# A change to a kernel

A Trainium2 kernel in raw Bass. Each change is traced through the code before it is run; then its result is given, and at the end why.

## The inputs

From the reference program:

~~~python
kernel_name = 'mk_prb_d1_jaxref_r8_b3a478'
_drawn_inputs = setup_inputs
def setup_inputs(seed: int=0):
    np.random.seed(seed)
    _w = jnp.asarray
    def _L0_attn_setup():
        import jax, jax.numpy as jnp
        import numpy as np
        B, N, D_MODEL, H, D_HEAD = (1, 256, 128, 16, 64)
        A0, A1, LIM = (1.0, 1.0, 1.0)
        def _fastmax_causal_p1(q, k, v):
            qn = jnp.max(jnp.linalg.norm(q, axis=-1), axis=-1)[..., None, None]
            kn = jnp.max(jnp.linalg.norm(k, axis=-1), axis=-1)[..., None, None]
            q = LIM * q / qn
            k = LIM * k / kn
            n = q.shape[2]
            kv = jnp.cumsum(k[..., :, None] * v[..., None, :], axis=2)
            num = A0 * jnp.cumsum(v, axis=2) + A1 * jnp.einsum('bhnd,bhnde->bhne', q, kv)
            ksum = jnp.cumsum(k, axis=2)
            den = A0 * jnp.arange(1, n + 1, dtype=q.dtype) + A1 * jnp.einsum('bhnd,bhnd->bhn', q, ksum)
            return num / den[..., None]
        key = jax.random.key(seed)
        ks = jax.random.split(key, 6)
        s = 1.0 / np.sqrt(D_MODEL).astype(np.float32)
        return {'X': jax.random.normal(ks[0], (B, N, D_MODEL), jnp.float32), 'Wq': jax.random.normal(ks[1], (H * D_HEAD, D_MODEL), jnp.float32) * s, 'Wk': jax.random.normal(ks[2], (H * D_HEAD, D_MODEL), jnp.float32) * s, 'Wv': jax.random.normal(ks[3], (H * D_HEAD, D_MODEL), jnp.float32) * s, 'Wo': jax.random.normal(ks[4], (D_MODEL, H * D_HEAD), jnp.float32) * s, 'bo': jnp.zeros((D_MODEL,), jnp.float32)}
    _L0_attn_in = _L0_attn_setup()
    def _L0_ffn_setup():
        import jax, jax.numpy as jnp
        import numpy as np
        NUM_EXPERTS = 8
        TOP_K = 2
        B, T, D, F = (4, 256, 128, 352)
        key = jax.random.key(seed)
        ks = jax.random.split(key, 5)
        return {'x': jax.random.normal(ks[0], (B, T, D), dtype=jnp.float32), 'router_w': jax.random.normal(ks[1], (D, NUM_EXPERTS), dtype=jnp.float32) * 0.02, 'gate_proj': jax.random.normal(ks[2], (NUM_EXPERTS, D, F), dtype=jnp.float32) * 0.02, 'up_proj': jax.random.normal(ks[3], (NUM_EXPERTS, D, F), dtype=jnp.float32) * 0.02, 'down_proj': jax.random.normal(ks[4], (NUM_EXPERTS, F, D), dtype=jnp.float32) * 0.02}
    _L0_ffn_in = _L0_ffn_setup()
    _d = {'L0_attn_X': _L0_attn_in['X'], 'L0_attn_Wq': _L0_attn_in['Wq'], 'L0_attn_Wk': _L0_attn_in['Wk'], 'L0_attn_Wv': _L0_attn_in['Wv'], 'L0_attn_Wo': _L0_attn_in['Wo'], 'L0_attn_bo': _L0_attn_in['bo'], 'L0_ffn_router_w': _L0_ffn_in['router_w'], 'L0_ffn_gate_proj': _L0_ffn_in['gate_proj'], 'L0_ffn_up_proj': _L0_ffn_in['up_proj'], 'L0_ffn_down_proj': _L0_ffn_in['down_proj']}
    _x0 = _d['L0_attn_X']
    _d['L0_attn_X'] = jax.random.normal(jax.random.fold_in(jax.random.key(seed), 1), (8, 1024, 128), dtype=_x0.dtype)
    del _x0
    return _d
def setup_inputs(seed=0):
    import zlib
    import numpy as np
    out = dict(_drawn_inputs(seed))
    spreads = {'L0_attn_bo': (0.0, 0.42)}
    factors = {'L0_ffn_router_w': 8.0,
     'L0_ffn_gate_proj': 8.0,
     'L0_ffn_up_proj': 8.0,
     'L0_ffn_down_proj': 8.0,
     'L0_attn_Wq': 8.0,
     'L0_attn_Wk': 8.0}
    for name, (base, spread) in spreads.items():
        noise = np.random.default_rng([zlib.crc32(name.encode()), seed]).standard_normal(out[name].shape)
        drawn = base * np.exp(spread * noise) if base else spread * noise
        out[name] = jnp.asarray(drawn.astype(out[name].dtype))
    for name, factor in factors.items():
        out[name] = (out[name] * factor).astype(out[name].dtype)
    return out
~~~

## The kernel

This version passes the check below. Parts that the changes do not touch are left out, as marked.

~~~python
import numpy as np
import concourse.bass as bass
from concourse import mybir
from contextlib import ExitStack
B, N, D = 8, 1024, 128
H, DH = 16, 64
E, F = 8, 352
P = 128
C = B * N // P
CB = N // P
HP = H // 2
NCP = CB // 2
# ... lines 13 to 26 stand in the diff
XR = 2 * CB
NB = 8
PIECES = [(b, 0, CB) for b in range(B - 1)] + [(B - 1, 0, CB // 2), (B - 1, CB // 2, CB)]
EPS = 1e-5
def build(nc, x, wkq, wv, wo, bo, rw, gate_up_w, down_head, down_tail, out):
    f32, f32r, bf16 = mybir.dt.float32, mybir.dt.float32r, mybir.dt.bfloat16
    i32 = mybir.dt.int32
    ALU, ACT, AX = mybir.AluOpType, mybir.ActivationFunctionType, mybir.AxisListType
    xs_d = nc.dram_tensor("sorted_tokens", (SLOTS, ROW), f32, kind="Internal").ap()
    ys_d = nc.dram_tensor("expert_rows", (K2 * B * N + SPARE * P, D), f32, kind="Internal").ap()
    ctx = ExitStack()
    with ctx:
        at = [nc.sbuf_base]
        def place(name, shape, dt=f32, size=4):
            n = size
            for d in shape[1:]:
                n *= d
            t = nc.alloc_sbuf_tensor_at(name, shape, dt, offset=at[0])
            at[0] += -(-n // 32) * 32
            return t
        at[0] = -(-at[0] // 32) * 32
        xa = place("xa", [P, C, D])
        ident = place("ident", [P, P])
        WoT = place("WoT", [P, HP, D])
        bob = place("bob", [P, D])
        causal = place("causal", [P, DH])
        before, ones = place("before", [P, P], bf16, 2), place("ones", [P, P], bf16, 2)
        nsel, psel = place("nsel", [P, 32]), place("psel", [P, P])
        fmask, floor = place("fmask", [P, 4]), place("floor", [P, 1])
        negf = place("negf", [P, 2])
# ... lines 57 to 63 stand in the diff
        onesf = place("onesf", [P, SUB])
        tile_e, tile_r = place("tile_e", [P, TILES + 3], i32), place("tile_r", [P, TILES + 3], i32)
        bns, mv = place("bns", [P, CB, 6]), place("mv", [P, CB, 2])
        tv, tr, tt = place("tv", [P, CB]), place("tr", [P, CB]), place("tt", [P, CB])
        L, L2, eqw = place("L", [P, 2, CB, E]), place("L2", [P, CB, E]), place("eqw", [P, CB, E])
        oh = place("oh", [P, K2, CB, E])
# ... lines 70 to 82 left out
        cvec = place("cvec", [P, HP])
        cntf = place("cntf", [P, 2])
        VC = place("VC", [P, 2, HP, V1], bf16, 2)
        sel = place("sel", [P, SUB, DH], bf16, 2)
        over_w = at[0]
        Wh, Wl = place("Wh", [P, 2 * H * DH], f32r), place("Wl", [P, 2 * H * DH], f32r)
# ... lines 89 to 94 stand in the diff
        xn = place("xn", [P, XR, ROW])
        shared = at[0]
        ks = place("ks", [P, NCP, HP, 2 * P])
        qs = place("qs", [P, NCP, HP, 2 * P])
        over_v = at[0]
        vaug = place("vaug", [P, 2, 2, HP, V1])
        A_at = at[0]
        A = place("A", [P, 2, 2, HP, DH])
# ... lines 103 to 105 left out
        num_at = at[0]
        num = place("num", [P, HP, 2, DH])
        numT = place("numT", [P, HP, P])
        yv = place("yv", [P, HP, DH])
        rden = place("rden", [P, 2, 2, 4])
        end_att = at[0]
        at[0] = over_w
        gu = place("gu", [P, E, 2, F])
        assert at[0] <= over_x
# ... lines 115 to 134 stand in the diff
        ge = place("ge", [P, TILES + 2, E])
        iot = place("iot", [P, TILES + 2])
        tef = place("tef", [P, TILES + 2])
        rowf = place("rowf", [P, TILES + 2])
        assert at[0] <= shared + 4 * 2 * P * HP * 2
        at[0] = shared + 4 * 2 * P * HP * NCP
# ... lines 141 to 146 stand in the diff
        end4 = at[0]
        assert max(end_att, end4) <= nc.sbuf_usable_end, (end_att, end4, nc.sbuf_usable_end)
        bank = [ctx.enter_context(nc.psum_tensor(f"bank{n}", [P, 512], f32)) for n in range(NB)]
        sems = {}
        def sem(name):
            sems[name] = ctx.enter_context(nc.semaphore(name))
            return sems[name]
        s_pass = sem("s_pass")
        x_in, w_in = [sem(f"x_in{n}") for n in range(B)], [sem(f"w_in{n}") for n in range(5)]
        s_pool, s_const, s_late = sem("s_pool"), sem("s_const"), sem("s_late")
        s_chain, s_bs, s_stat, s_sqrt, s_rs = sem("s_chain"), sem("s_bs"), sem("s_stat"), sem("s_sqrt"), sem("s_rs")
        s_wh, s_wl, s_wrl, s_wvh, s_wvl = sem("s_wh"), sem("s_wl"), sem("s_wrl"), sem("s_wvh"), sem("s_wvl")
        z_tail = sem("z_tail")
        n_xn = sem("n_xn")
        a_x, a_l, a_f, a_n, a_vc, a_c, a_r, a_KT, a_S, a_D, a_I, a_N, a_V, a_T, a_O = (
            sem(f"a_{n}") for n in ("x", "l", "f", "n", "vc", "c", "r", "KT", "S", "D", "I", "N", "V", "T", "O"))
        e_xh, e_xs, e_L, e_f, e_sq, e_mx, e_xsr, e_vcf, e_vc, e_R, e_c, e_rk, e_kn, e_A, e_st, e_rd, e_num, e_v, e_nT, e_y = (
            sem(f"e_{n}") for n in ("xh", "xs", "L", "f", "sq", "mx", "xsr", "vcf", "vc", "R", "c", "rk", "kn", "A", "st",
                                    "rd", "num", "v", "nT", "y"))
        e_n1 = sem("e_n1")
        s_mx, s_croot, s_mm, s_exp, s_rows = sem("s_mx"), sem("s_croot"), sem("s_mm"), sem("s_exp"), sem("s_rows")
        e_q0, e_q, r_slot, r_pad = sem("e_q0"), sem("e_q"), sem("r_slot"), sem("r_pad")
        c_m = [sem("c_m0"), sem("c_m1")]
# ... lines 170 to 180 stand in the diff
        def ev(n, c, k=0):
            return n * (c + AHEAD) + k + 1
# ... lines 183 to 190 stand in the diff
            return 3 if b < B - 1 else 1
        def uses_x(G):
# ... lines 193 to 281 left out
        def pbank(*job):
            return bank[AT[job] % NB]
# ... lines 284 to 309 left out
        def _(sp):
            sp.dma_start(xa[:, 0:CB, :], x[0]).then_inc(x_in[0], 16)
            sp.dma_start(wraw[:, 0:H * DH], wkq[:, 0:H * DH]).then_inc(w_in[0], 16)
            sp.dma_start(wraw[:, H * DH:2 * H * DH], wkq[:, H * DH:2 * H * DH]).then_inc(w_in[1], 16)
            sp.dma_start(rwf[:], rw).then_inc(w_in[2], 16)
            sp.dma_start(xa[:, CB:2 * CB, :], x[1]).then_inc(x_in[1], 16)
            sp.dma_start(wvraw[:], wv).then_inc(w_in[3], 16)
            sp.dma_start(WoT[:], wo).then_inc(w_in[4], 16)
            sp.dma_start(bob[:], bo.rearrange("(a d) -> a d", a=1).broadcast_to([P, D])).then_inc(w_in[4], 16)
            for n in range(2, B):
                sp.dma_start(xa[:, n * CB:(n + 1) * CB, :], x[n]).then_inc(x_in[n], 16)
            sp.wait_ge(s_blank, 2)
            sp.dma_start(xs_d[E * CAP:SLOTS, :].rearrange("(t p) d -> p t d", p=P), blank[:]).then_inc(z_tail, 16)
            sp.wait_ge(a_n, 2 * B * NCP)
            for n in range(E):
# ... lines 325 to 331 stand in the diff
            sp.dma_start(dn[0:F - 2 * P, 2], down_tail).then_inc(f_dn, 16)
# ... lines 333 to 357 stand in the diff
                for k in range(K2):
                    rows = ys_d[(b + B * k) * N:(b + B * k + 1) * N, :].rearrange("(p c) d -> p c d", p=P)
                    sp.dma_start(er[:, b % OB, k, lo:hi], rows[:, lo:hi, :]).then_inc(o_in[n], 16)
            for s in range(OB):
                sp.wait_ge(o_out[s], 16 * sum(b % OB == s for b, lo, hi in PIECES))
        @block.gpsimd
        def _(pool):
            pool.memset(ident[:], 0.0).then_inc(s_pool, 1)
            pool.wait_ge(s_pool, 1)
            pool.affine_select(out=ident[:], in_=ident[:], compare_op=ALU.not_equal, fill=1.0,
                               base=0, pattern=[[-1, P]], channel_multiplier=1).then_inc(s_const, 1)
            pool.wait_ge(s_wl, 2)
            for t, v in ((blank[:], 0.0), (psel[:], 0.0), (sel[:], 0.0), (tri[:], 1.0), (before[:], 1.0), (ones[:], 1.0),
                         (onesf[:], 1.0), (first[:], 1.0),
# ... lines 372 to 378 stand in the diff
            pool.affine_select(out=before[:], in_=before[:], compare_op=ALU.is_gt, fill=0.0,
                               base=0, pattern=[[1, P]], channel_multiplier=-1).then_inc(s_late, 1)
            pool.iota(ord8[:], pattern=[[-1, E]], base=E, channel_multiplier=0,
                      allow_small_or_imprecise_dtypes=True).then_inc(s_late, 1)
            pool.iota(run[:], pattern=[[CAP, E]], base=0, channel_multiplier=0,
                      allow_small_or_imprecise_dtypes=True).then_inc(s_late, 1)
            pool.iota(iop[:], pattern=[[0, 1]], base=0, channel_multiplier=1,
                      allow_small_or_imprecise_dtypes=True).then_inc(s_late, 1)
            pool.iota(cntf[:, 0:1], pattern=[[0, 1]], base=0, channel_multiplier=DH,
                      allow_small_or_imprecise_dtypes=True).then_inc(s_late, 1)
            pool.iota(meta[:].rearrange("p (b c) k m -> p b c k m", b=B)[:, :, :, :, 0],
                      pattern=[[N, B], [1, CB], [B * N, K2]], base=0, channel_multiplier=CB,
                      allow_small_or_imprecise_dtypes=True).then_inc(s_late, 1)
            pool.memset(first[:, :, 0:1], 0.0).then_inc(s_late, 1)
            pool.iota(dump[:], pattern=[[P, RT]], base=K2 * B * N, channel_multiplier=1).then_inc(s_late, 1)
            pool.wait_ge(s_late, 9)
            for g in range(4):
                pool.affine_select(out=psel[:], in_=psel[:], compare_op=ALU.not_equal, fill=1.0, base=-32 * g,
                                   pattern=[[-1, 2], [0, DH]], channel_multiplier=1).then_inc(s_late, 1)
                pool.wait_ge(s_late, 10 + g)
            for n in range(6):
                pool.affine_select(out=sel[:], in_=sel[:], compare_op=ALU.not_equal, fill=1.0,
                                   base=-(DH * (n // 3) + SUB * (n % 3)), pattern=[[-1, SUB], [0, DH]],
                                   channel_multiplier=1).then_inc(s_late, 1)
# ... lines 403 to 415 left out
            def within(step, n):
                if n == 0:
                    pool.wait_ge(a_N, 2 * step + 1)
                if n == 1:
                    pool.wait_ge(a_V, min(2 * (step + 2) + 2, 2 * C))
                if n == 2:
                    pool.wait_ge(a_O, step)
                if n == 3:
                    pool.wait_ge(a_D, 2 * (step + 1) + 2)
                if n == 4:
                    pool.wait_ge(a_T, step + 1)
            for b in range(B):
                pool.wait_ge(r_slot, b + 1)
                if b == 0:
                    pool.wait_ge(z_tail, 16)
# ... lines 431 to 442 stand in the diff
                        put_meta(b * CB + c, 0)
                        scatter(b * CB + c, 0)
                        if c > 0:
# ... lines 446 to 460 stand in the diff
                        put_meta(b * CB + c, 0)
                        scatter(b * CB + c, 0)
                        within(step + 3 + (n + 1) // 5, (n + 1) % 5)
                        second(b * CB + c - 1)
                    second(C - 1)
                    continue
                for c in range(CB):
                    g = b * CB + c
                    if b < B - 2:
                        step = b * CB + 4 + c
                        pool.wait_ge(a_N, 2 * step + 1)
                    else:
                        step = b * CB + 4 + c // 2
                        if c % 2 == 0:
                            pool.wait_ge(a_N, 2 * step + 1)
                        else:
                            pool.wait_ge(a_f, 8 * (NCP * (b + 1) + step % CB // 2) + 4 * (step % 2) + 2)
                    put_meta(g, 0)
                    scatter(g, 0)
                    if c > 0:
                        if b < B - 2 or c % 2 == 0:
                            pool.wait_ge(a_D, 2 * (step + 1) + 2)
                        else:
                            pool.wait_ge(a_T, step + 1)
# ... lines 485 to 513 stand in the diff
            def normalise(g):
                b = g // CB
# ... lines 516 to 518 left out
                act.activation(xn[:, g % XR, 0:D], xa[:, g, :], ACT.Identity,
                               scale=rstd[:, g % XR:g % XR + 1], bias=nmr[:, g % XR:g % XR + 1]).then_inc(n_xn, 1)
            def x_hi(G):
                act.wait_ge(a_x, G + 1)
                act.activation(xTh[:, G % NCP].rearrange("p c i -> p (c i)"), pbank("x", G)[:, 0:2 * P], ACT.Copy).then_inc(e_xh, 1)
            def square(G, f):
# ... lines 525 to 528 left out
                src = ks if f < 4 else qs
# ... lines 530 to 592 left out
            for g in range(C):
# ... lines 594 to 633 left out
                if b == B - 1 and c in (5, 6):
                    if c == 5:
                        act.wait_ge(a_N, 2 * (g - 1) + 2)
                        act.wait_ge(f_te, 1)
                    for e in range(4 * (c - 5), 4 * (c - 5) + 4):
                        act.wait_ge(f_w[e], 16)
# ... lines 640 to 671 stand in the diff
                ins.then_inc(s_chain, 1)
                dve.wait_ge(s_chain, links[0])
            def rsqrt(dst, val, root, tmp):
                link(dve.reciprocal(dst, root))
                link(dve.tensor_tensor(tmp, dst, dst, ALU.mult))
                link(dve.tensor_tensor(tmp, tmp, val, ALU.mult))
                link(dve.tensor_scalar(tmp, tmp, -0.5, 1.5, ALU.mult, ALU.add))
# ... lines 679 to 751 left out
                dve.tensor_copy(cvec[:], pbank("C", b)[:, 0:HP]).then_inc(e_c, 1)
# ... lines 753 to 760 left out
            def heads(g):
                for hg in range(2):
# ... lines 763 to 766 left out
                    for par in range(2):
# ... lines 768 to 773 left out
                        for t in range(2):
                            last = dve.tensor_tensor(num[halves(t), 4 * hg:4 * hg + 4, 1, :], v[halves(1 - t), :, 0:DH],
                                                     rden[halves(1 - t), hg, 1].unsqueeze(2).broadcast_to([DH, 4, DH]), ALU.mult)
                            last.then_inc(e_num if t == 1 else e_n1, 1)
            def state(g):
                b, c = g // CB, g % CB
                for t in range(1 if c == CB - 1 else 2):
                    for hg in range(2):
# ... lines 782 to 788 left out
                        else:
                            if t == 1:
                                dve.wait_ge(e_st, st_no(b, c, 0, hg))
                            dve.tensor_tensor(new, d, st[:, s % 4, hs, :].rearrange("p h e -> p (h e)"), ALU.add).then_inc(e_st, 1)
            def attended(g):
                dve.wait_ge(a_O, g + 1)
                dve.tensor_tensor(xa[:, g, :], pbank("O", g)[:, 0:D], xa[:, g, :], ALU.add).then_inc(e_y, 1)
            def add_bias(b):
                if b == 0:
                    dve.wait_ge(w_in[4], 32)
                dve.wait_ge(n_xn, CB * (b + 1))
                xb = xa[:, b * CB:(b + 1) * CB, :]
# ... lines 801 to 810 stand in the diff
                link(dve.tensor_tensor(eqw[:], src, best[:].unsqueeze(2).broadcast_to(bc), ALU.is_equal))
                link(dve.tensor_tensor(eqw[:], eqw[:], ord8[:].unsqueeze(1).broadcast_to(bc), ALU.mult))
# ... lines 813 to 815 left out
            def choose_first(b):
                if b == 0:
                    dve.wait_ge(s_late, 8)
                dve.wait_ge(e_L, NCP * (b + 1))
# ... lines 820 to 836 left out
            def place_rows(b):
                dve.wait_ge(a_r, b + 1)
                cs = slice(b * CB, (b + 1) * CB)
                src = pbank("R", b)
                link(dve.tensor_tensor(t8[:], src[:, 0:E], run[:], ALU.add))
                dve.tensor_tensor(run[:], src[:, E:2 * E], run[:], ALU.add).then_inc(e_rk, 1)
                link(dve.tensor_tensor(incl[:], incl[:], t8[:].unsqueeze(2).broadcast_to([P, E, CB]), ALU.add))
                for k in range(K2):
                    links[0] += 1
                    dve.tensor_tensor(posn[:, k], oh[:, k], incl[:].rearrange("p e c -> p c e"), ALU.mult).then_inc(s_chain, 1)
# ... lines 847 to 852 left out
                link(dve.tensor_tensor(wtop[:, 1], wtop[:, 0], mm[:], ALU.mult))
                dve.tensor_copy(meta[:, cs, :, 1], wtop[:].rearrange("p k c -> p c k")).then_inc(r_slot, 1)
            def pads_of():
                dve.wait_ge(e_rk, B)
                links[0] += 1
# ... lines 858 to 878 stand in the diff
            for t, v in ((nsel, 0.0), (fmask, 0.0), (floor, 1.0), (negf, -1.0)):
                links[0] += 1
# ... lines 881 to 950 left out
            for g in range(C):
# ... lines 952 to 1005 left out
                    if c == 2:
                        choose_second()
# ... lines 1008 to 1020 stand in the diff
                if b == B - 1 and c >= 6:
                    for e in range(6 * (c - 6), 6 if c == 6 else E):
# ... lines 1023 to 1044 stand in the diff
                if b >= OB and lo == 0:
                    dve.wait_ge(o_out[s], 16)
                o_ = ot[:, s, lo:hi]
                link(dve.tensor_tensor(o_, er[:, s, 0, lo:hi], xa[:, b * CB + lo:b * CB + hi, :], ALU.add))
# ... lines 1049 to 1057 stand in the diff
                return pe.matmul(dst, ah, bl, start=False, stop=stop)
            def transpose_x(G):
                wait_bank(pe, "x", G)
                pe.wait_ge(n_xn, 2 * G + 2)
                for i in range(2):
                    last = pe.transpose(pbank("x", G)[:, P * i:P * i + P], xn[:, (2 * G + i) % XR, 0:D], ident[:])
                last.then_inc(a_x, 1)
            def fill(G, f):
# ... lines 1066 to 1071 left out
                for i in range(2):
                    w = slice(P * (2 * f + i), P * (2 * f + i) + P)
                    last = split3(pbank("f", G, f)[:, 2 * P * i:2 * P * i + 2 * P].rearrange("p (c i) -> p c i", c=2),
# ... lines 1075 to 1238 left out
            for g in range(C):
# ... lines 1240 to 1280 left out
                    if c % 2 == 0:
                        logits(G)
# ... lines 1283 to 1289 stand in the diff
            expert_reg = [pe.alloc_register(f"expert{n}") for n in range(4)]
            def load_expert(i, r):
                pe.reg_load(expert_reg[r % 4], tile_e[0:1, bass.ds(i + 2, 1)])
            def tile_expert(r):
# ... lines 1294 to 1341 stand in the diff
    down = a("ffn_down_proj")
    return {
        "x": a("attn_X").reshape(B, CB, P, D).transpose(0, 2, 1, 3),
        "wkq": np.concatenate([a("attn_Wk").T, a("attn_Wq").T], axis=1),
        "wv": a("attn_Wv").reshape(HP, 2, DH, D).transpose(3, 1, 0, 2).reshape(D, H * DH),
        "wo": a("attn_Wo").reshape(D, HP, P).transpose(2, 1, 0),
# ... lines 1348 to 1367 left out
~~~

## The check

Each version is built for the chip and then run in the instruction-level simulator with its race detector on. The run must end, and the outputs must be finite and agree with the reference within bounds. A version can fail by a data race, a semaphore race, a deadlock, NaN or inf, wrong values, a read of memory that it has not written, or a refusal by the build. The simulator fills memory that was never written with NaN and refuses most reads of bytes that still belong to an earlier tile.

## Change 1, to the kernel above

~~~diff
--- before.py
+++ after.py
@@ -13,14 +13,16 @@
 SUB = 2 * CB
 V1 = DH + 1
 K2 = 2
-TILES = K2 * C + E
-TAIL = 10
-CAP = B * N + P
+W = 2 * P
+TILES = K2 * C // 2 + E
+TAIL = 18
+CAP = B * N + W
 SLOTS = E * CAP + TAIL * P
 ROW = D + 4
 DST, WGT = D, D + 1
-SPARE = E + TAIL
+SPARE = 2 * E + TAIL
 RT = 8
+RD = RT // 2
 OB = 4
 FT = 3
 AHEAD = 8
@@ -57,7 +59,7 @@
         rstd, nmr = place("rstd", [P, XR]), place("nmr", [P, XR])
         slot, meta = place("slot", [P, XR, K2], i32), place("meta", [P, C, K2, 2])
         run, cnt, til, endt, padf = (place(n, [P, E]) for n in ("run", "cnt", "til", "endt", "padf"))
-        cnti, pad = place("cnti", [P, E], i32), place("pad", [P, E], i32)
+        cnti, pad = place("cnti", [P, E], i32), place("pad", [P, 2, E], i32)
         gap = place("gap", [P, E])
         ord8 = place("ord8", [P, E])
         iop, dump = place("iop", [P, 1]), place("dump", [P, RT], i32)
@@ -89,6 +91,7 @@
         sq = place("sq", [P, 4, 512])
         over_x = at[0]
         xTh, xTl = place("xTh", [P, NCP, 2, P], f32r), place("xTl", [P, NCP, 2, P], f32r)
+        wv_at = at[0]
         wvraw = place("wvraw", [P, H * DH])
         at[0] += 4 * 3 * NCP * P - 2560
         Wvh, Wvl = place("Wvh", [P, H * DH], f32r), place("Wvl", [P, H * DH], f32r)
@@ -115,20 +118,18 @@
         at[0] = over_x
         dn = place("dn", [P, FT, E, D])
         xt = place("xt", [P, RT, ROW])
-        xtTh, xtTl = place("xtTh", [P, 2, P], f32r), place("xtTl", [P, 2, P], f32r)
+        xtTh, xtTl = place("xtTh", [P, 2, W], f32r), place("xtTl", [P, 2, W], f32r)
         wdi = place("wdi", [P, RT], i32)
-        sl = place("sl", [P, 2, F])
-        act_ = place("act_", [P, 2, FT * P])
-        aT = place("aT", [P, 2, FT, P])
+        aT = place("aT", [P, 2, FT, W])
         yt = place("yt", [P, RT, D])
         assert at[0] <= shared, (at[0], shared)
         at[0] = A_at
         wraw = place("wraw", [P, 2 * H * DH])
-        at[0] = num_at
+        at[0] = num_at + 4 * HP * 2 * DH
         tri = place("tri", [P, P])
         at[0] = st_at
         blank = place("blank", [P, TAIL, ROW])
-        assert at[0] <= num_at
+        assert at[0] <= num_at + 4 * HP * 2 * DH
         at[0] = shared
         guh = place("guh", [P, E, 2, F], f32r)
         at[0] = shared
@@ -141,6 +142,11 @@
         gul = place("gul", [P, E, 2, F], f32r)
         at[0] = shared + 4 * 2 * P * HP * NCP
         blank2 = place("blank2", [P, E, ROW])
+        at[0] = over_v
+        cw = place("cw", [P, RD, 2, 2, F], f32r)
+        assert at[0] <= num_at
+        at[0] = wv_at
+        blank3 = place("blank3", [P, E, ROW])
         at[0] = shared
         er = place("er", [P, OB, K2, CB, D])
         ot = place("ot", [P, OB, CB, D])
@@ -170,11 +176,10 @@
         c_out = [[sem(f"c_out{k}{s}") for s in range(2)] for k in range(K2)]
         s_blank = sem("s_blank")
         f_w, f_wh, f_wl = [sem(f"f_w{n}") for n in range(E)], sem("f_wh"), sem("f_wl")
-        f_dn, f_dz = sem("f_dn"), sem("f_dz")
-        f_xt, f_sc = [sem(f"f_xt{n}") for n in range(RT)], [sem(f"f_sc{n}") for n in range(RT)]
-        f_xT, f_xTh, f_xTl, f_wd, f_g, f_u, f_sl, f_act, f_aT, f_aTc, f_y, f_yt = (
-            sem(f"f_{n}") for n in
-            ("xT", "xTh", "xTl", "wd", "g", "u", "sl", "act", "aT", "aTc", "y", "yt"))
+        f_dn, f_cw = sem("f_dn"), [sem(f"f_cw{n}") for n in range(RD)]
+        f_xt, f_sc = [sem(f"f_xt{n}") for n in range(RD)], [sem(f"f_sc{n}") for n in range(RT)]
+        f_xT, f_xTh, f_xTl, f_wd, f_gu, f_sl, f_act, f_y, f_yt = (
+            sem(f"f_{n}") for n in ("xT", "xTh", "xTl", "wd", "gu", "sl", "act", "y", "yt"))
         o_in, o_out = [sem(f"o_in{n}") for n in range(len(PIECES))], [sem(f"o_out{n}") for n in range(OB)]
         o_b = sem("o_b")
         f_ms, f_te = sem("f_ms"), sem("f_te")
@@ -183,8 +188,9 @@
         def start_ahead(eng, *pairs, spare=0):
             for s, n in pairs:
                 eng.sem_inc(s, n * AHEAD - spare)
-        def landed(r):
-            return 1 if r < RT - 2 else 2
+        LANDED = 2
+        def rows_in(t):
+            return min(P, F - P * t)
         def halves(n):
             return slice(DH * n, DH * n + DH)
         def rank_at(b):
@@ -325,7 +331,9 @@
                 if n > 1:
                     sp.wait_ge(a_N, 2 * (C - CB + n - 2) + 2)
                 sp.dma_start(gu[:, n], gate_up_w[:, n]).then_inc(f_w[n], 16)
-            sp.wait_ge(f_dz, 1)
+            sp.wait_ge(a_V, 2 * C)
+            for r in range(RT):
+                sp.wait_ge(f_sc[r], 16 * LANDED)
             sp.dma_start(dn[:, 0], down_head[:, 0]).then_inc(f_dn, 16)
             sp.wait_ge(a_N, 2 * (C - 2) + 2)
             sp.dma_start(dn[:, 1], down_head[:, 1]).then_inc(f_dn, 16)
@@ -333,25 +341,34 @@
             for k in range(K2):
                 for s in range(2):
                     sp.wait_ge(c_out[k][s], 16 * (C // 2))
-            for r in range(RT):
-                sp.wait_ge(f_sc[r], 16 * landed(r))
             sp.wait_ge(f_te, 1)
-            sp.wait_ge(f_ms, 3)
+            sp.wait_ge(f_ms, 2)
             tile_reg = [sp.alloc_register(f"row{n}") for n in range(2)]
             def load_tile(i, r):
                 sp.reg_load(tile_reg[r % 2], tile_r[0:1, bass.ds(i, 1)])
-                row = sp.snap(tile_reg[r % 2], min_val=0, max_val=SLOTS - P)
-                sp.dma_start(xt[:, r, :], xs_d[bass.ds(row, P), :]).then_inc(f_xt[r], 16)
+                row = sp.snap(tile_reg[r % 2], min_val=0, max_val=SLOTS - W)
+                sp.dma_start(xt[:, 2 * r:2 * r + 2, :],
+                             xs_d[bass.ds(row, W), :].rearrange("(t p) d -> p t d", p=P)).then_inc(f_xt[r], 16)
+            expert = [sp.alloc_register(f"of_row{n}") for n in range(2)]
+            def load_weights(i, r):
+                sp.reg_load(expert[r % 2], tile_e[0:1, bass.ds(i + 2, 1)])
+                ex = sp.snap(expert[r % 2], min_val=0, max_val=E - 1)
+                for part, w in enumerate((guh, gul)):
+                    sp.dma_start(cw[:, r, part].rearrange("p g f -> p (g f)").bitcast(f32),
+                                 w[:, bass.ds(ex, 1), :, :].rearrange("p a g f -> p (a g f)").bitcast(f32)).then_inc(f_cw[r], 16)
             load_tile(0, 0)
-            with sp.Fori(0, TILES // RT) as i4:
-                for r in range(RT):
-                    i = i4 * RT + r
-                    sp.wait_ge(f_yt, ev(1, i - RT + 1))
-                    sp.wait_ge(f_wd, ev(1, i - RT + 1))
+            sp.wait_ge(a_N, 2 * C)
+            sp.wait_ge(f_wl, E)
+            load_weights(0, 0)
+            with sp.Fori(0, TILES // RD) as i4:
+                for r in range(RD):
+                    i = i4 * RD + r
+                    sp.wait_ge(f_yt, ev(2, i - RD + 1, 1))
                     sp.sem_inc(s_pass, 1)
-                    load_tile(i + 1, (r + 1) % RT)
+                    load_tile(i + 1, (r + 1) % RD)
+                    load_weights(i + 1, (r + 1) % RD)
             for r in range(RT):
-                sp.wait_ge(f_sc[r], 16 * (TILES // RT + landed(r)))
+                sp.wait_ge(f_sc[r], 16 * (TILES // RD + LANDED))
             for n, (b, lo, hi) in enumerate(PIECES):
                 if b >= OB:
                     sp.wait_ge(o_b, b - OB + 1)
@@ -372,7 +389,7 @@
                          (xsr[:], 0.0), (pre[:, 0:1], 0.0), (vaug[:, :, :, :, DH:V1], 1.0), (xn[:, :, D:ROW], 0.0)):
                 pool.memset(t, v).then_inc(s_pool, 1)
             pool.wait_ge(s_pool, 13)
-            pool.iota(blank[:, :, DST], pattern=[[P, TAIL]], base=K2 * B * N + E * P, channel_multiplier=1,
+            pool.iota(blank[:, :, DST], pattern=[[P, TAIL]], base=K2 * B * N + 2 * E * P, channel_multiplier=1,
                       allow_small_or_imprecise_dtypes=True).then_inc(s_blank, 2)
             pool.affine_select(out=tri[:], in_=tri[:], compare_op=ALU.is_ge, fill=0.0,
                                base=0, pattern=[[1, P]], channel_multiplier=-1).then_inc(s_late, 1)
@@ -431,12 +448,16 @@
                 if b == B - 1:
                     pool.wait_ge(a_N, 2 * (b * CB + 1) + 2)
                     pool.memset(blank2[:], 0.0).then_inc(s_blank, 1)
-                    pool.wait_ge(s_blank, 3)
+                    pool.wait_ge(a_vc, B)
+                    pool.memset(blank3[:], 0.0).then_inc(s_blank, 1)
+                    pool.wait_ge(s_blank, 4)
+                    pool.iota(blank3[:, :, DST], pattern=[[P, E]], base=K2 * B * N + E * P, channel_multiplier=1,
+                              allow_small_or_imprecise_dtypes=True).then_inc(s_blank, 1)
                     pool.iota(blank2[:, :, DST], pattern=[[P, E]], base=K2 * B * N, channel_multiplier=1,
                               allow_small_or_imprecise_dtypes=True).then_inc(s_blank, 1)
                     pool.iota(iot[:], pattern=[[1, TILES + 2]], base=0, channel_multiplier=0,
                               allow_small_or_imprecise_dtypes=True).then_inc(s_blank, 1)
-                    pool.wait_ge(s_blank, 5)
+                    pool.wait_ge(s_blank, 7)
                     step = C - CB + 2
                     for c in range(3):
                         within(step, (0, 1, 3)[c])
@@ -446,15 +467,11 @@
                             within(step, 2 * c)
                             second(b * CB + c - 1)
                     pool.wait_ge(r_pad, 1)
-                    for e in range(E):
-                        within(step + 1 + e // 5, e % 5)
-                        pool.indirect_dma_start(xs_d, bass.IndirectOffsetOnAxis(ap=pad[:, e:e + 1], axis=0),
-                                                blank2[:, e, :], None).then_inc(f_sc[e], 16)
-                    for r in range(RT - 2, RT):
-                        within(step + 2, r - RT + 5)
-                        pool.wait_ge(f_sc[r], 16)
-                        pool.indirect_dma_start(ys_d, bass.IndirectOffsetOnAxis(ap=dump[0:16, r:r + 1], axis=0),
-                                                blank2[0:16, r, 0:D], None).then_inc(f_sc[r], 16)
+                    for n in range(2 * E):
+                        t, ex = n // E, n % E
+                        within(step + 1 + t, ex * 5 // E)
+                        pool.indirect_dma_start(xs_d, bass.IndirectOffsetOnAxis(ap=pad[:, t, ex:ex + 1], axis=0),
+                                                (blank3 if t else blank2)[:, ex, :], None).then_inc(f_sc[ex], 16)
                     for c in range(3, CB):
                         n = 2 * (c - 3)
                         within(step + 3 + n // 5, n % 5)
@@ -485,29 +502,28 @@
                         second(g - 1)
                 pool.wait_ge(a_T, step + 1)
                 second(b * CB + CB - 1)
-            pool.wait_ge(a_V, 2 * C)
-            pool.memset(dn[:, FT - 1], 0.0).then_inc(f_dz, 1)
             for k in range(K2):
                 for s in range(2):
                     pool.wait_ge(c_out[k][s], 16 * (C // 2))
-            pool.memset(act_[:], 0.0).then_inc(f_ms, 1)
             pool.memset(xt[:, RT - 2:RT, D:ROW], 0.0).then_inc(f_ms, 1)
-            pool.memset(aT[:], 0.0).then_inc(f_ms, 1)
-            with pool.Fori(0, TILES // RT) as i4:
-                for r in range(RT):
-                    i = i4 * RT + r
-                    pool.wait_ge(f_sc[r], 16 * (i4 + landed(r)))
-                    pool.wait_ge(f_wd, ev(1, i))
-                    pool.wait_ge(f_yt, ev(1, i))
-                    pool.sem_inc(s_pass, 1)
-                    pool.indirect_dma_start(ys_d, bass.IndirectOffsetOnAxis(ap=wdi[:, r:r + 1], axis=0),
-                                            yt[:, r, :], None).then_inc(f_sc[r], 16)
+            pool.memset(aT[:, 1], 0.0).then_inc(f_ms, 1)
+            with pool.Fori(0, TILES // RD) as i4:
+                for r in range(RD):
+                    i = i4 * RD + r
+                    for h in range(2):
+                        q = 2 * r + h
+                        pool.wait_ge(f_sc[q], 16 * (i4 + LANDED))
+                        pool.wait_ge(f_wd, ev(1, i))
+                        pool.wait_ge(f_yt, ev(2, i, h))
+                        pool.sem_inc(s_pass, 1)
+                        pool.indirect_dma_start(ys_d, bass.IndirectOffsetOnAxis(ap=wdi[:, q:q + 1], axis=0),
+                                                yt[:, q, :], None).then_inc(f_sc[q], 16)
             for r in range(RT):
-                pool.wait_ge(f_sc[r], 16 * (TILES // RT + landed(r)))
+                pool.wait_ge(f_sc[r], 16 * (TILES // RD + LANDED))
         @block.scalar
         def _(act):
-            start_ahead(act, (f_xTh, 1), (f_sl, 1))
-            start_ahead(act, (f_yt, 1), spare=2)
+            start_ahead(act, (f_xTh, 1), (f_sl, FT))
+            start_ahead(act, (f_yt, 2), spare=2)
             def batch_root(b):
                 act.wait_ge(s_stat, b + 1)
                 act.activation(tr[:], tv[:], ACT.Sqrt).then_inc(s_sqrt, 1)
@@ -640,32 +656,39 @@
                         act.activation(guh[:, e], gu[:, e], ACT.Copy).then_inc(f_wh, 1)
             def tile_hi(i, s, src=bank[0]):
                 act.wait_ge(f_xT, ev(1, i))
-                act.wait_ge(f_u, ev(1, i - 2))
-                act.activation(xtTh[:, s, :], src[:, 0:P], ACT.Copy).then_inc(f_xTh, 1)
+                act.wait_ge(f_gu, ev(FT, i - 2, FT - 1))
+                act.activation(xtTh[:, s, :], src[:, 0:W], ACT.Copy).then_inc(f_xTh, 1)
             tile_hi(0, 0, pbank("tile"))
             heads_out(C - 1)
             act.preload_act_table(ACT.Silu)
-            def result(i, r, s, uses):
+            def gate_out(i, s, t):
+                k = rows_in(t)
+                act.wait_ge(f_gu, ev(FT, i, t))
+                if t == 0:
+                    act.wait_ge(f_y, ev(1, i - 2))
+                act.activation(aT[0:k, s, t, :], bank[1 + FT * s + t][0:k, 0:W], ACT.Silu).then_inc(f_sl, 1)
+            def result(i, r, h, uses):
+                q = 2 * r + h
                 act.wait_ge(f_y, ev(1, i))
-                act.wait_ge(f_sc[r], 16 * uses)
-                act.activation(yt[:, r, :], bank[6 + s][:, 0:D], ACT.Copy, scale=xt[:, r, WGT:WGT + 1]).then_inc(f_yt, 1)
-            with act.Fori(0, TILES // RT) as i4:
-                for r in range(RT):
-                    i, s = i4 * RT + r, r % 2
+                act.wait_ge(f_sc[q], 16 * uses)
+                act.activation(yt[:, q, :], bank[7][:, P * h:P * h + P], ACT.Copy, scale=xt[:, q, WGT:WGT + 1]).then_inc(f_yt, 1)
+            with act.Fori(0, TILES // RD) as i4:
+                for r in range(RD):
+                    i, s = i4 * RD + r, r % 2
+                    gate_out(i, s, 0)
+                    gate_out(i, s, 1)
                     tile_hi(i + 1, 1 - s)
-                    act.wait_ge(f_g, ev(1, i))
-                    act.wait_ge(f_act, ev(1, i - 2))
-                    act.activation(sl[:, s, :], bank[1 + s][:, 0:F], ACT.Silu).then_inc(f_sl, 1)
-                    result(i - 2, (r - 2) % RT, s, i4 + 1)
-            result(TILES - 2, RT - 2, 0, TILES // RT + 1)
-            result(TILES - 1, RT - 1, 1, TILES // RT + 1)
+                    gate_out(i, s, 2)
+                    for h in range(2):
+                        result(i - 1, (r - 1) % RD, h, i4 + (1 if r == 0 else 2))
+            for h in range(2):
+                result(TILES - 1, RD - 1, h, TILES // RD + 1)
             for n, (b, lo, hi) in enumerate(PIECES):
                 act.wait_ge(o_b, n + 1)
                 act.dma_start(out[b, :, lo:hi], ot[:, b % OB, lo:hi]).then_inc(o_out[b % OB], 16)
         @block.vector
         def _(dve):
             start_ahead(dve, (f_xTl, 1), (f_wd, 1), (f_act, 1))
-            start_ahead(dve, (f_aTc, 1), spare=1)
             links = [0]
             def link(ins):
                 links[0] += 1
@@ -801,10 +824,11 @@
                 link(dve.tensor_tensor(xb, xb, bob[:].unsqueeze(1).broadcast_to([P, CB, D]), ALU.add))
             def tile_lo(i, s, src=bank[0]):
                 dve.wait_ge(f_xTh, ev(1, i))
-                dve.tensor_tensor(xtTl[:, s, :], src[:, 0:P], xtTh[:, s, :], ALU.subtract).then_inc(f_xTl, 1)
+                dve.tensor_tensor(xtTl[:, s, :], src[:, 0:W], xtTh[:, s, :], ALU.subtract).then_inc(f_xTl, 1)
             def tile_meta(i, r, uses):
-                dve.wait_ge(f_sc[r], 16 * (uses + landed(r)))
-                dve.tensor_copy(wdi[:, r:r + 1], xt[:, r, DST:DST + 1]).then_inc(f_wd, 1)
+                for q in (2 * r, 2 * r + 1):
+                    dve.wait_ge(f_sc[q], 16 * (uses + LANDED))
+                dve.tensor_copy(wdi[:, 2 * r:2 * r + 2], xt[:, 2 * r:2 * r + 2, DST]).then_inc(f_wd, 1)
             bc = [P, CB, E]
             full = [P, TILES + 2, E]
             def first_of(best, src, k):
@@ -858,21 +882,23 @@
                 dve.memset(tile_e[:], 0).then_inc(s_chain, 1)
                 link(dve.scalar_tensor_tensor(cnt[:], ord8[:], float(CAP), run[:], ALU.mult, ALU.add))
                 link(dve.tensor_scalar(cnt[:], cnt[:], -float(E * CAP), None, ALU.add))
-                link(dve.tensor_scalar(til[:], cnt[:], float(P - 1), None, ALU.add))
+                link(dve.tensor_scalar(til[:], cnt[:], float(W - 1), None, ALU.add))
                 link(dve.tensor_copy(cnti[:], til[:]))
-                link(dve.tensor_single_scalar(cnti[:], cnti[:], 7, ALU.logical_shift_right))
+                link(dve.tensor_single_scalar(cnti[:], cnti[:], 8, ALU.logical_shift_right))
                 link(dve.tensor_copy(til[:], cnti[:]))
                 link(dve.tensor_tensor_scan(endt[:], onesf[:, 0:E], til[:], 0.0, ALU.mult, ALU.add))
                 link(dve.tensor_scalar(padf[:], run[:], iop[:, 0:1], None, ALU.add))
-                dve.tensor_copy(pad[:], padf[:]).then_inc(r_pad, 1)
+                link(dve.tensor_copy(pad[:, 0], padf[:]))
+                link(dve.tensor_scalar(padf[:], padf[:], float(P), None, ALU.add))
+                dve.tensor_copy(pad[:, 1], padf[:]).then_inc(r_pad, 1)
             def tiles_of():
-                link(dve.tensor_scalar(gap[:], til[:], -float(P), float(CAP), ALU.mult, ALU.add))
+                link(dve.tensor_scalar(gap[:], til[:], -float(W), float(CAP), ALU.mult, ALU.add))
                 link(dve.tensor_tensor(ge[:], iot[:].unsqueeze(2).broadcast_to(full), endt[:].unsqueeze(1).broadcast_to(full), ALU.is_ge))
                 link(dve.tensor_reduce(tef[:], ge[:], AX.X, ALU.add))
             def rows_of():
                 link(dve.tensor_tensor(ge[:], ge[:], gap[:].unsqueeze(1).broadcast_to(full), ALU.mult))
                 link(dve.tensor_reduce(rowf[:], ge[:], AX.X, ALU.add))
-                link(dve.scalar_tensor_tensor(rowf[:], iot[:], float(P), rowf[:], ALU.mult, ALU.add))
+                link(dve.scalar_tensor_tensor(rowf[:], iot[:], float(W), rowf[:], ALU.mult, ALU.add))
                 link(dve.tensor_copy(tile_r[:, 0:TILES + 2], rowf[:]))
                 link(dve.tensor_scalar(tef[:], tef[:], float(E - 1), None, ALU.min))
                 dve.tensor_copy(tile_e[:, 2:TILES + 2], tef[:, 0:TILES]).then_inc(f_te, 1)
@@ -1008,13 +1034,13 @@
                 if b == B - 1 and c == 2:
                     pads_of()
                 if b == B - 1 and c == 3:
-                    dve.wait_ge(s_blank, 5)
+                    dve.wait_ge(s_blank, 7)
                     tiles_of()
                 if b == B - 1 and c == 4:
                     rows_of()
                 if b == B - 1 and c == 6:
                     for r in range(RT):
-                        dve.wait_ge(f_sc[r], 16 * landed(r))
+                        dve.wait_ge(f_sc[r], 16 * LANDED)
                 if g == C - 1:
                     tile_lo(0, 0, pbank("tile"))
                     tile_meta(0, 0, 0)
@@ -1023,22 +1049,22 @@
                         dve.wait_ge(f_wh, e + 1)
                         dve.tensor_tensor(gul[:, e], gu[:, e], guh[:, e], ALU.subtract).then_inc(f_wl, 1)
             attended(C - 1)
-            def hidden_out(i, s):
-                dve.wait_ge(f_aT, ev(1, i))
-                dve.wait_ge(f_y, ev(1, i - 2))
-                dve.tensor_copy(aT[:, s].rearrange("p t i -> p (t i)"), bank[5][:, 0:FT * P]).then_inc(f_aTc, 1)
-            dve.wait_ge(f_ms, 3)
-            with dve.Fori(0, TILES // RT) as i4:
-                for r in range(RT):
-                    i, s = i4 * RT + r, r % 2
+            def inner(i, s, t):
+                k = rows_in(t)
+                a_ = aT[0:k, s, t, :]
+                dve.wait_ge(f_sl, ev(FT, i, t))
+                last = dve.tensor_tensor(a_, bank[1 + FT * s + t][0:k, W:2 * W], a_, ALU.mult)
+                if t == FT - 1:
+                    last.then_inc(f_act, 1)
+            dve.wait_ge(f_ms, 2)
+            with dve.Fori(0, TILES // RD) as i4:
+                for r in range(RD):
+                    i, s = i4 * RD + r, r % 2
+                    inner(i, s, 0)
+                    inner(i, s, 1)
                     tile_lo(i + 1, 1 - s)
-                    tile_meta(i + 1, (r + 1) % RT, i4 if r < RT - 1 else i4 + 1)
-                    hidden_out(i - 1, 1 - s)
-                    dve.wait_ge(f_sl, ev(1, i))
-                    dve.wait_ge(f_u, ev(1, i))
-                    dve.wait_ge(f_aT, ev(1, i - 2))
-                    dve.tensor_tensor(act_[:, s, 0:F], bank[3 + s][:, 0:F], sl[:, s, :], ALU.mult).then_inc(f_act, 1)
-            hidden_out(TILES - 1, 1)
+                    tile_meta(i + 1, (r + 1) % RD, i4 if r < RD - 1 else i4 + 1)
+                    inner(i, s, 2)
             for n, (b, lo, hi) in enumerate(PIECES):
                 s = b % OB
                 dve.wait_ge(o_in[n], 16 * K2)
@@ -1049,9 +1075,8 @@
                 dve.tensor_tensor(o_, o_, er[:, s, 1, lo:hi], ALU.add).then_inc(o_b, 1)
         @block.tensor
         def _(pe):
-            start_ahead(pe, (f_xT, 1), (f_g, 1), (f_u, 1))
-            start_ahead(pe, (f_aT, 1), spare=1)
-            start_ahead(pe, (f_y, 1), spare=2)
+            start_ahead(pe, (f_xT, 1), (f_gu, FT))
+            start_ahead(pe, (f_y, 1), spare=1)
             def split3(dst, ah, al, bh, bl, start=True, stop=True):
                 pe.matmul(dst, ah, bh, start=start, stop=False)
                 pe.matmul(dst, al, bh, start=False, stop=False)
@@ -1283,7 +1308,9 @@
                 if g == C - 1:
                     wait_bank(pe, "tile")
                     pe.wait_ge(f_xt[0], 16)
-                    pe.transpose(pbank("tile")[:, 0:P], xt[:, 0, 0:D], ident[:]).then_inc(f_xT, 1)
+                    for h in range(2):
+                        last = pe.transpose(pbank("tile")[:, P * h:P * h + P], xt[:, h, 0:D], ident[:])
+                    last.then_inc(f_xT, 1)
                 turn(g)
             project(C - 1)
             pe.wait_ge(e_y, C)
@@ -1294,48 +1321,49 @@
                 return pe.snap(expert_reg[r % 4], min_val=0, max_val=E - 1)
             def transpose_tile(i, r):
                 pe.wait_ge(f_xTl, ev(1, i - 1))
-                pe.transpose(bank[0][:, 0:P], xt[:, r, 0:D], ident[:]).then_inc(f_xT, 1)
-            def gate_up(i, s, ex, g, free, done):
-                pe.wait_ge(free, ev(1, i - 2))
-                wh = guh[:, bass.ds(ex, 1), g, :].rearrange("p a f -> p (a f)")
-                wl = gul[:, bass.ds(ex, 1), g, :].rearrange("p a f -> p (a f)")
-                split3(bank[1 + 2 * g + s][:, 0:F], xtTh[:, s, :], xtTl[:, s, :], wh, wl).then_inc(done, 1)
-            def transpose_hidden(i, s):
+                for h in range(2):
+                    last = pe.transpose(bank[0][:, P * h:P * h + P], xt[:, 2 * r + h, 0:D], ident[:])
+                last.then_inc(f_xT, 1)
+            def gate_up(i, r, s, t, uses):
+                k = rows_in(t)
+                if t == 0:
+                    pe.wait_ge(f_cw[r], 32 * uses)
+                    pe.wait_ge(f_act, ev(1, i - 2))
+                    pe.wait_ge(f_xTl, ev(1, i))
+                for g in range(2):
+                    wh, wl = (cw[:, r, part, g, P * t:P * t + k] for part in range(2))
+                    last = split3(bank[1 + FT * s + t][0:k, W * g:W * g + W], wh, wl, xtTh[:, s, :], xtTl[:, s, :])
+                last.then_inc(f_gu, 1)
+            def down_(i, s, ex):
                 pe.wait_ge(f_act, ev(1, i))
-                pe.wait_ge(f_aTc, ev(1, i - 1))
-                for t in range(FT):
-                    last = pe.transpose(bank[5][:, P * t:P * t + P], act_[:, s, P * t:P * t + P], ident[:])
-                last.then_inc(f_aT, 1)
-            def down_(i, s, ex):
-                pe.wait_ge(f_aTc, ev(1, i))
-                pe.wait_ge(f_yt, ev(1, i - 2))
-                for t in range(FT):
-                    last = pe.matmul(bank[6 + s][:, 0:D], aT[:, s, t, :], dn[:, t, bass.ds(ex, 1), :].rearrange("p a f -> p (a f)"),
-                                     start=(t == 0), stop=(t == FT - 1))
+                pe.wait_ge(f_yt, ev(2, i - 2 + 1, 1))
+                for h in range(2):
+                    for t in range(FT):
+                        k = rows_in(t)
+                        last = pe.matmul(bank[7][:, P * h:P * h + P], aT[0:k, s, t, P * h:P * h + P],
+                                         dn[0:k, t, bass.ds(ex, 1), :].rearrange("p a f -> p (a f)"),
+                                         start=(t == 0), stop=(t == FT - 1))
                 last.then_inc(f_y, 1)
-            pe.wait_ge(f_ms, 3)
+            pe.wait_ge(f_ms, 2)
             pe.wait_ge(f_te, 1)
-            for n in (-2, -1, 0):
+            for n in (-1, 0):
                 load_expert(n, n)
             pe.wait_ge(f_wl, E)
             pe.wait_ge(f_dn, 48)
-            with pe.Fori(0, TILES // RT) as i4:
-                ex2, ex1 = tile_expert(-2), tile_expert(-1)
-                for r in range(RT):
-                    i, s = i4 * RT + r, r % 2
+            with pe.Fori(0, TILES // RD) as i4:
+                ex1 = tile_expert(-1)
+                for r in range(RD):
+                    i, s = i4 * RD + r, r % 2
                     ex = tile_expert(r)
-                    pe.wait_ge(f_xTl, ev(1, i))
-                    gate_up(i, s, ex, 0, f_sl, f_g)
-                    pe.wait_ge(f_xt[(r + 1) % RT], 16 * (i4 + 1) if r < RT - 1 else 16 * (i4 + 2))
-                    transpose_tile(i + 1, (r + 1) % RT)
-                    transpose_hidden(i - 1, 1 - s)
-                    gate_up(i, s, ex, 1, f_act, f_u)
+                    gate_up(i, r, s, 0, i4 + 1)
+                    gate_up(i, r, s, 1, i4 + 1)
+                    pe.wait_ge(f_xt[(r + 1) % RD], 16 * (i4 + 1) if r < RD - 1 else 16 * (i4 + 2))
+                    transpose_tile(i + 1, (r + 1) % RD)
+                    gate_up(i, r, s, 2, i4 + 1)
                     load_expert(i + 1, r + 1)
-                    down_(i - 2, s, ex2)
-                    ex2, ex1 = ex1, ex
-            transpose_hidden(TILES - 1, 1)
-            for n in (TILES - 2, TILES - 1):
-                down_(n, n % 2, tile_expert(n))
+                    down_(i - 1, 1 - s, ex1)
+                    ex1 = ex
+            down_(TILES - 1, 1, tile_expert(TILES - 1))
 def laid_out(inputs):
     def a(name):
         return np.asarray(inputs["L0_" + name])
~~~

### Trace

1. Hunks in order.
- Constants: W=256, TILES=72, TAIL=18, CAP=8448, SPARE=34, RD=4.
- `pad` becomes [P,2,E]; `wv_at` marks `wvraw`.
- `xtTh`, `xtTl`, `aT` widen to W; `sl`, `act_` go; `tri` moves behind `num`, so `blank` may cover `num`.
- New `cw` (f32r) at `over_v`, `blank3` at `wv_at`.
- Semaphores: `f_cw[4]`, `f_xt[4]`, `f_gu`; LANDED=2; `rows_in` gives 128, 128, 96.
- SP: `dn` loads after `a_V` and `f_sc`; two-slot tile loads; `load_weights` copies `guh`/`gul` to `cw` at a register index.
- Pool: `blank3` fill, 16 pad scatters, memsets of `dn` and `act_` removed, two `ys_d` scatters per tile.
- ACT: `gate_out` (banks 1 to 6 into `aT`), `result` from bank 7.
- DVE: `inner`, two-slot `tile_meta`, `pads_of` with W.
- PE: two transposes per tile, `gate_up` with `cw` stationary, `down_` into bank 7.

2. Space, bytes per partition. From `wv_at` to `shared`: 4096 + 3584 + 8192 + `xn` 8448 = 24320, and 8192 more from `over_x`: 32512. The new layout there: `dn` 12288, `xt` 4224, `xtTh`/`xtTl` 4096, `wdi` 32, `aT` 6144, `yt` 4096 = 30880, which fits. `cw` is 4·2·2·352·4 = 22528. From `over_v`: `vaug` 8320, `A` 8192, then lines 103 to 105, which are left out. `st` has at least 4 slots of HP×V1; at fp32 that gives 8320 and a total of 24832. `blank` is 9504 bytes from `st_at`, against the 8320 of `st` plus 4096. Neither assert can be fully formed from printed lines; the estimate clears both.

3. `blank3` is 4224 bytes at `wv_at`: it covers `wvraw` and 128 bytes of the gap, not `Wvh`. It also lies in `dn` bytes 8192 to 12288 (`dn[:, 2]`) and the first 128 bytes of `xt` slot 0. Do the `dn` or `xt` loads overwrite it while pad scatters read it? SP waits `f_sc[r] >= 32` for all r before the first `dn` load; each `f_sc[ex]` gets exactly two scatters (t=0, 1), so 32 means both landed. `load_tile(0, 0)` follows on SP. The memset waits `a_vc >= B`, a late PE count, long after the one-time split of `wvraw`.

4. `s_blank`: 2 from the first iota, 3 and 4 from two memsets, wait 4, three iotas to 7, waits at 7 on Pool and DVE. The counts agree. Pad destinations: `blank2` 16384..17407, `blank3` 17408..18431, `blank` 18432..20735; `ys_d` has 16384+34·128 = 20736 rows. Pads cover rows run..run+255, at most CAP per expert.

5. Tail rows. Tiles used number at least 64; tile i past the last sits at E·CAP + (i − endt)·256, for i up to 72: nine tiles, 2304 rows = TAIL·P. The largest start is SLOTS − W, the snap bound.

6. Removed `dn` memset: `down_` reads `dn[0:k, t]` with k=96 at t=2, which `down_tail` writes. `aT[0:96, s, 2]` is written by `gate_out`. Its wait on `a_V` moved to SP. `down_(-1, 1)` reads `aT[:, 1]`, zeroed before `f_ms >= 2`, and `result(-1, 3, h)` scales by `xt` slots 6 and 7, also memset.

7. Start values: `f_xTh`, `f_xTl`, `f_wd`, `f_act`, `f_xT` 8; `f_sl`, `f_gu` 24; `f_yt` 14; `f_y` 7. `down_(i)` leaves `f_y` = i+9 = ev(1,i). `result(-1)` gives 15, 16 = ev(2,−1,h). `down_(i)` waits ev(2,i−1,1) = 2i+16: 14 at i=−1 (met), 16 at i=0 (after `result(-1)`), so bank 7 is free. The h=1 group's `start` clears the bank's bits after the h=0 group ended; the Trainium skill, PSUM page, says only bits are cleared and matmuls complete in order, so the h=0 data stands.

8. Banks 1 to 6. Gate and up now share one bank. `gate_out` waits `f_gu` ev(3,i,t), raised after both g groups; `inner` waits `f_sl`, so ACT and DVE read in turn. Rewrite at i+2 waits `f_act` ev(1,i), raised by `inner(i,s,2)` only. That increment sits on the last DVE instruction of an in-order queue and covers t=0 and 1. `gate_out` t=0 waits `f_y` ev(1,i−2) before overwriting `aT[s]`.

9. `f_sc[q]` for `yt`. Scatter i raises it to 16·(i4+3). `result(i−1)` with r>0 belongs to trip i4 and needs 16·(i4+2): matches. With r=0 the tile belongs to trip i4−1 and needs 16·(i4+1): matches. The last, tile 71 (i4=17), needs 16·19 = TILES//RD+1. `tile_meta(i+1)` waits 16·(uses+2), the scatter of tile i−3, before rewriting `wdi`. `result(-1)` writes `yt` slots 6, 7 before `result(3)` on ACT, with semaphore chains between.

10. Reload of `xt` and `cw` slot (r+1)%4 at trip i waits `f_yt >= ev(2,i−3,1)` = 2i+12. At i=0, 1 this is met at start; slots 1, 2 are fresh, and `f_ms >= 2` precedes. At i=2 it is 16, after `result(-1)` read slots 6, 7. In general `result(i−3)` follows `down_(i−3)`, which follows `gate_up(i−3)` and the transposes on PE, so `cw` and the xt data are read. The wait on `f_wd` was removed: is `tile_meta(i−3)` done reading DST? It is issued on DVE before `inner(i−4,s,2)`, whose `f_act` and the later `inner(i−3,s,2)` gate `down_(i−3)`, hence `result(i−3)`. The chain closes it.

11. `f_cw[r]`: two DMAs per use, wait 32·(i4+1); slot 0 is loaded before the loop and at r=3, giving 64 for trip 1. The next pair is issued only after that slot's consumer, so 32·n is unambiguous. `load_weights(72)` reads `tile_e` column 74 of 75, zero from the memset. The first load waits `a_N >= 2C` and `f_wl >= E`. `cw` covers `vaug`, `A`, `kn` and part of `st`; their readers are printed only in part, and `a_N` at 128 is the last PE product of the heads. The final `cw` load has no waiter, but it writes above `over_v`, while `er` and `ot` take 49152 bytes from `shared`; its source `guh` lies under `er`. The `er` loads follow waits on `f_sc >= 320`, which require tile 71's scatter, not the `f_cw[0]` completion of `load_weights(72, 0)`.

12. That last point is followed. `load_weights(72, 0)` is issued at i=71, reading `guh[:, 0]`, bytes 0..2816 from `shared`, and `gul[:, 0]`. No engine waits `f_cw[0]` for 32·19: PE's last wait on it is 32·18 at i=68. SP then waits only on `f_sc` and `o_b`, and issues the load into `er[:, 0, 0]`, bytes 0..4096 from `shared`, over the same bytes. The Trainium skill, DMA page, states that the same queue does not order two DMAs; only the completion semaphore does. No wait on that semaphore lies between the read of `guh[:, 0]` and the write of `er`.

13. Operands: `cw` is DMA-written through an f32 view and read as f32r by matmul, holding values already rounded; whether the build accepts that the Trainium skill does not say. No wait cycle appears: `tile_meta(i+1)` needs only scatter i−3, and `tile_lo(i+1)` waits `f_xTh` after PE waited `f_xt`.

14. Weighing. Counts, banks and pads close. The unordered pair of step 12 exists on every schedule, at the end of the loop, though the stray copy is never used. A build refusal over `cw` would come earlier but is not shown by printed lines. The forecast is a data race between the last `load_weights` read of `guh` and the first `er` load.

Verdict before the run: it fails with a data race (chance of passing: 17 in 100).

### Result

The version passed the check. It also gave the right result on a Trainium2 chip.

## Why change 1 passed

A near version read memory that it had not written, or went out of bounds:

~~~text
RuntimeError: Attempt to read data for sbuf tensor guh__155 (id: 112) accessed memory that's potentially conflicting with
  - guh_146 (line 46, 
~~~

From that version to this one (the hunks that bear on the fault; 11 others are left out):

~~~diff
--- before.py
+++ after.py
@@ -145,10 +146,6 @@
         cw = place("cw", [P, RD, 2, 2, F], f32r)
         assert at[0] <= num_at
-        at[0] = over_v
-        cw_ = place("cw_", [P, RD, 2, 2, F])
-        at[0] = shared
-        guh_ = place("guh_", [P, E, 2, F])
-        at[0] = shared + 4 * 2 * P * HP * NCP
-        gul_ = place("gul_", [P, E, 2, F])
+        at[0] = wv_at
+        blank3 = place("blank3", [P, E, ROW])
         at[0] = shared
         er = place("er", [P, OB, K2, CB, D])
@@ -357,7 +354,7 @@
                 sp.reg_load(expert[r % 2], tile_e[0:1, bass.ds(i + 2, 1)])
                 ex = sp.snap(expert[r % 2], min_val=0, max_val=E - 1)
-                for part, w in enumerate((guh_, gul_)):
-                    sp.dma_start(cw_[:, r, part].rearrange("p g f -> p (g f)"),
-                                 w[:, bass.ds(ex, 1), :, :].rearrange("p a g f -> p (a g f)")).then_inc(f_cw[r], 16)
+                for part, w in enumerate((guh, gul)):
+                    sp.dma_start(cw[:, r, part].rearrange("p g f -> p (g f)").bitcast(f32),
+                                 w[:, bass.ds(ex, 1), :, :].rearrange("p a g f -> p (a g f)").bitcast(f32)).then_inc(f_cw[r], 16)
             load_tile(0, 0)
             sp.wait_ge(a_N, 2 * C)
~~~

The most fragile new access is `load_weights`, which copies `guh` and `gul` into `cw` from SP. The Trainium skill, DMA: Bandwidth & Descriptors, states that a float32r destination always casts and that only GpSimd DMAs cast. SP therefore needs fp32 views.

The near version placed second tensors, `guh_`, `gul_` and `cw_`, over the same bytes. ACT writes those bytes as `guh[:, e]`, and no printed line writes `guh_`. The message names that pair: the read of `guh__155` conflicts with `guh_146`. The rule comes from the message: a DMA's read under one name is refused while the bytes belong to another tensor. This version keeps the written names and adds `.bitcast(f32)` on both sides, after `sp.wait_ge(f_wl, E)`. The alias version on a chip: not run.

The unwaited `load_weights(72, 0)` does exist. It reads `guh[:, 0]` under `er[:, 0, 0]`, and `gul[:, 0]`, 32768 bytes above `shared`, under `ot[:, 0]`. The same page states that on one queue of one DMA engine, a later descriptor's completion implies an earlier one has finished reading. Both DMAs span 128 partitions on SP's queue, and DVE writes `ot` only after `dve.wait_ge(o_in[n], 16 * K2)`. That is likely why no race was reported; no message confirms it. Nothing reads that last copy, and `cw` starts 65536 bytes above `shared`, clear of the 49152 bytes of `er` and `ot`.

The trace in hindsight. Step 12 went wrong: "the same queue does not order two DMAs; only the completion semaphore does." That warning concerns a DMA that reads what an earlier DMA writes. The pair here is the reverse, an earlier read and a later write, and the same section grants that the earlier descriptor has finished reading. The step assumed the rule covers both directions. The printed code shows `guh` as the source of `load_weights` and both DMAs as `sp.dma_start` over 128 partitions. The step also missed that `gul[:, 0]` lies under `ot[:, 0]`. Step 14 then ranked the pair as certain while noting that the copy "is never used".

Step 13 left its question open. For the DMA itself the DMA page does state the cast rule that `.bitcast(f32)` satisfies, and the step did not use it. The build refusal raised in step 14 did not occur. No step noted that the view keeps the written tensor name. The counts of steps 2, 4, 5, 7, 9 and 10 recount correctly.

To carry over. Before calling two DMAs on SP's queue a race, check the direction: an earlier write needs a wait on a completion semaphore, while an earlier read has finished once a later descriptor on the same queue and engine completes. When a DMA needs another dtype for placed SBUF bytes, check that it views the tensor that was written rather than a second tensor at the same offset.
